# Attention pass: value weighting moved to GpSimd, score copy moved to ScalarE, separate buffers for the one-hot gaps, output projection split in two

A Trainium2 kernel in raw Bass, reviewed for correctness before it was run.

## The reference

~~~python
import numpy as np
import jax
import jax.numpy as jnp
def _softmax(x, axis=-1):
    return jax.nn.softmax(x, axis=axis)
def _gelu(x):
    return jax.nn.gelu(x, approximate=True)
def _silu(x):
    return jax.nn.silu(x)
def _sigmoid(x):
    return jax.nn.sigmoid(x)
def _layernorm(x, axis=-1, eps=1e-05):
    m = jnp.mean(x, axis=axis, keepdims=True)
    v = jnp.var(x, axis=axis, keepdims=True)
    return (x - m) / jnp.sqrt(v + eps)
def _scatter_add(tgt, idx, src, axis=0):
    return tgt.at[idx].add(src)
def _segment_sum(src, seg, n):
    return jax.ops.segment_sum(src, seg, n)
kernel_name = 'mk_gnn_preln_d2_gnn_r32_5655b1'
def setup_inputs(seed: int=0):
    np.random.seed(seed)
    _w = jnp.asarray
    def _rec_inputs():
        import jax
        import jax.numpy as jnp
        _gk = jax.random.key(seed)
        x = -0.0003713 + 1 * jax.random.normal(jax.random.fold_in(_gk, 1), (50000, 256), jnp.float32)
        _s = jax.random.randint(jax.random.fold_in(_gk, 2), (12500,), 0, 50000, jnp.int32)
        _d = jax.random.randint(jax.random.fold_in(_gk, 3), (12500,), 0, 50000, jnp.int32)
        _loop = jnp.arange(50000, dtype=jnp.int32)
        src = jnp.concatenate([_s, _d, _loop])
        dst = jnp.concatenate([_d, _s, _loop])
        _o = jnp.argsort(dst, stable=True)
        src = src[_o]
        dst = dst[_o]
        return (x, src, dst)
    x, src, dst = _rec_inputs()
    def _L0_gnn_setup():
        import jax, jax.numpy as jnp
        import numpy as np
        N = 50000
        E = 25000
        DIM = 256
        H = 8
        D = DIM // H
        key = jax.random.key(seed)
        ks = jax.random.split(key, 12)
        s = 1.0 / np.sqrt(DIM)
        return {'x': jax.random.normal(ks[0], (N, DIM), dtype=jnp.float32), 'Wq': jax.random.normal(ks[1], (DIM, DIM), dtype=jnp.float32) * s, 'bq': jax.random.normal(ks[2], (DIM,), dtype=jnp.float32) * 0.01, 'Wk': jax.random.normal(ks[3], (DIM, DIM), dtype=jnp.float32) * s, 'bk': jax.random.normal(ks[4], (DIM,), dtype=jnp.float32) * 0.01, 'Wv': jax.random.normal(ks[5], (DIM, DIM), dtype=jnp.float32) * s, 'bv': jax.random.normal(ks[6], (DIM,), dtype=jnp.float32) * 0.01, 'Wo': jax.random.normal(ks[7], (DIM, DIM), dtype=jnp.float32) * s, 'bo': jax.random.normal(ks[8], (DIM,), dtype=jnp.float32) * 0.01, 'src': jax.random.randint(ks[9], (E,), 0, N, dtype=jnp.int32), 'dst': jax.random.randint(ks[10], (E,), 0, N, dtype=jnp.int32)}
    _L0_gnn_all = _L0_gnn_setup()
    _L0_gnn_in = {k: v for k, v in _L0_gnn_all.items() if k in ('Wq', 'bq', 'Wk', 'bk', 'Wv', 'bv', 'Wo', 'bo')}
    del _L0_gnn_all
    def _L1_gnn_setup():
        import jax, jax.numpy as jnp
        import numpy as np
        N, E, D, L = (50000, 50000, 256, 3)
        EPS = 1e-05
        key = jax.random.key(seed)
        ks = jax.random.split(key, 10)
        x = jax.random.normal(ks[0], (N, D), dtype=jnp.float32)
        edge_index = jax.random.randint(ks[1], (2, E), 0, N, dtype=jnp.int32)
        mask_embed = jax.random.normal(ks[2], (D,), dtype=jnp.float32)
        s = 1.0 / np.sqrt(D)
        Wl = jax.random.normal(ks[3], (L, D, D), dtype=jnp.float32) * s
        Wr = jax.random.normal(ks[4], (L, D, D), dtype=jnp.float32) * s
        b = jax.random.normal(ks[5], (L, D), dtype=jnp.float32) * 0.01
        gamma = 1.0 + 0.1 * jax.random.normal(ks[6], (L, D), dtype=jnp.float32)
        beta = 0.1 * jax.random.normal(ks[7], (L, D), dtype=jnp.float32)
        rmean = 0.1 * jax.random.normal(ks[8], (L, D), dtype=jnp.float32)
        rvar = 0.5 + jax.random.uniform(ks[9], (L, D), dtype=jnp.float32)
        return {'x': x, 'edge_index': edge_index, 'mask_embed': mask_embed, 'Wl': Wl, 'Wr': Wr, 'b': b, 'gamma': gamma, 'beta': beta, 'rmean': rmean, 'rvar': rvar}
    _L1_gnn_all = _L1_gnn_setup()
    _L1_gnn_in = {k: v for k, v in _L1_gnn_all.items() if k in ('mask_embed', 'Wl', 'Wr', 'b', 'gamma', 'beta', 'rmean', 'rvar')}
    del _L1_gnn_all
    return {'x': x, 'src': src, 'dst': dst, 'L0_gnn_Wq': _L0_gnn_in['Wq'], 'L0_gnn_bq': _L0_gnn_in['bq'], 'L0_gnn_Wk': _L0_gnn_in['Wk'], 'L0_gnn_bk': _L0_gnn_in['bk'], 'L0_gnn_Wv': _L0_gnn_in['Wv'], 'L0_gnn_bv': _L0_gnn_in['bv'], 'L0_gnn_Wo': _L0_gnn_in['Wo'], 'L0_gnn_bo': _L0_gnn_in['bo'], 'L1_gnn_mask_embed': _L1_gnn_in['mask_embed'], 'L1_gnn_Wl': _L1_gnn_in['Wl'], 'L1_gnn_Wr': _L1_gnn_in['Wr'], 'L1_gnn_b': _L1_gnn_in['b'], 'L1_gnn_gamma': _L1_gnn_in['gamma'], 'L1_gnn_beta': _L1_gnn_in['beta'], 'L1_gnn_rmean': _L1_gnn_in['rmean'], 'L1_gnn_rvar': _L1_gnn_in['rvar']}
def reference(x, src, dst, L0_gnn_Wq, L0_gnn_bq, L0_gnn_Wk, L0_gnn_bk, L0_gnn_Wv, L0_gnn_bv, L0_gnn_Wo, L0_gnn_bo, L1_gnn_mask_embed, L1_gnn_Wl, L1_gnn_Wr, L1_gnn_b, L1_gnn_gamma, L1_gnn_beta, L1_gnn_rmean, L1_gnn_rvar):
    import jax
    import jax.numpy as jnp
    def _L0_gnn_ref(x, Wq, bq, Wk, bk, Wv, bv, Wo, bo, src, dst):
        import jax, jax.numpy as jnp
        import numpy as np
        N = 50000
        E = 25000
        DIM = 256
        H = 8
        D = DIM // H
        q = (x @ Wq.T + bq).reshape(N, H, D)
        k = (x @ Wk.T + bk).reshape(N, H, D)
        v = (x @ Wv.T + bv).reshape(N, H, D)
        scores = jnp.einsum('ehd,ehd->eh', q[src], k[dst]) / jnp.sqrt(jnp.float32(D))
        smax = jax.ops.segment_max(scores, dst, num_segments=N)
        e = jnp.exp(scores - smax[dst])
        ssum = jax.ops.segment_sum(e, dst, num_segments=N)
        probs = e / ssum[dst]
        out = jax.ops.segment_sum(v[src] * probs[:, :, None], dst, num_segments=N)
        out = out.reshape(N, DIM)
        return out @ Wo.T + bo
    def _L1_gnn_ref(x, edge_index, mask_embed, Wl, Wr, b, gamma, beta, rmean, rvar):
        import jax, jax.numpy as jnp
        import numpy as np
        N, E, D, L = (50000, 50000, 256, 3)
        EPS = 1e-05
        src, dst = (edge_index[0], edge_index[1])
        h = x.at[0].set(mask_embed)
        deg = jax.ops.segment_sum(jnp.ones((src.shape[0],), h.dtype), dst, num_segments=N)
        deg = jnp.maximum(deg, 1.0)[:, None]
        for i in range(L):
            agg = jax.ops.segment_sum(h[src], dst, num_segments=N) / deg
            z = agg @ Wl[i] + b[i] + h @ Wr[i]
            z = (z - rmean[i]) * jax.lax.rsqrt(rvar[i] + EPS) * gamma[i] + beta[i]
            if i != L - 1:
                z = jax.nn.relu(z)
            z = z + h
            h = z
        return h
    edge_index = jnp.stack([src, dst])
    h = jnp.maximum(_layernorm(x, axis=-1), 0.0)
    x = x + _L0_gnn_ref(h, L0_gnn_Wq, L0_gnn_bq, L0_gnn_Wk, L0_gnn_bk, L0_gnn_Wv, L0_gnn_bv, L0_gnn_Wo, L0_gnn_bo, src, dst)
    h = jnp.maximum(_layernorm(x, axis=-1), 0.0)
    x = x + _L1_gnn_ref(h, edge_index, L1_gnn_mask_embed, L1_gnn_Wl, L1_gnn_Wr, L1_gnn_b, L1_gnn_gamma, L1_gnn_beta, L1_gnn_rmean, L1_gnn_rvar)
    return x
_drawn_inputs = setup_inputs
def setup_inputs(seed=0):
    import zlib
    import numpy as np
    out = dict(_drawn_inputs(seed))
    spreads = {}
    factors = {'L0_gnn_bq': 64.0,
     'L0_gnn_bk': 64.0,
     'L0_gnn_bv': 8.0,
     'L0_gnn_bo': 8.0,
     'L1_gnn_mask_embed': 8.0,
     'L1_gnn_b': 8.0}
    for name, (base, spread) in spreads.items():
        noise = np.random.default_rng([zlib.crc32(name.encode()), seed]).standard_normal(out[name].shape)
        drawn = base * np.exp(spread * noise) if base else spread * noise
        out[name] = jnp.asarray(drawn.astype(out[name].dtype))
    for name, factor in factors.items():
        out[name] = (out[name] * factor).astype(out[name].dtype)
    return out
~~~

## The kernel before

This version passed the check below.

Parts that the change does not touch are left out, as marked.

~~~python
from contextlib import ExitStack
import concourse.bass as bass
from concourse import mybir
F32 = mybir.dt.float32
F32R = mybir.dt.float32r
I32 = mybir.dt.int32
ALU = mybir.AluOpType
ACT = mybir.ActivationFunctionType
AX = mybir.AxisListType
P = 128
QT = 4
BODY = 2 * QT
SKIP = 1 << 20
NEG = 1.0e30
EPS = 1e-5
class Plan:
    def __init__(self, n, e, d, heads):
        self.N, self.E, self.D, self.H = n, e, d, heads
        self.hd = d // heads
        self.C = d // P
        self.turns = -(-n // (P * BODY))
        self.NT = self.turns * BODY
# ... lines 23 to 30 left out
def quad_rows(t, base, cols=None):
    v = t[bass.ds(base, QT * P), :] if cols is None else t[bass.ds(base, QT * P), cols[0]:cols[1]]
    return v.rearrange("(t p) d -> p t d", p=P)
def ragged(table, base, rows, tile):
    full, rest = rows // P, rows % P
    out = []
# ... lines 37 to 41 left out
def constants(nc, ctx, pl):
    c = {}
    for name, shape, dt in (("ident", [P, P], F32), ("ones", [P, P], F32), ("iota", [P, QT, P], F32),
# ... lines 45 to 47 left out
        c[name] = ctx.enter_context(nc.sbuf_tensor(name, shape, dt))
# ... lines 49 to 57 left out
def edge_tables(nc, pl, con, src, dst, link_dram, idx_out, pay_out):
    EC, NT = pl.EC, pl.NT
    with ExitStack() as ctx:
        def sb(n, s, d=F32):
            return ctx.enter_context(nc.sbuf_tensor(n, s, d))
        def sem(n):
            return ctx.enter_context(nc.semaphore(n))
# ... lines 65 to 73 left out
        ps_row = ctx.enter_context(nc.psum_tensor("ps_row", [P, 512], F32))
        ps_col = ctx.enter_context(nc.psum_tensor("ps_col", [P, 512], F32))
# ... lines 76 to 81 left out
        def _(sp):
            sp.wait_ge(padded, 1)
            flat = lambda a, n: a.rearrange("(p c) -> p c", c=n)
            sp.dma_start(dst_i[0:1, 1:EC + 2], flat(dst[0:EC + 1], EC + 1)).then_inc(edges_in, 16)
            mid = dst[EC - 1:EC - 1 + (P - 2) * EC]
            sp.dma_start(dst_i[1:P - 1, 0:EC], flat(mid, EC)).then_inc(edges_in, 16)
            with nc.allow_non_contiguous_dma("the two neighbours past a partition's edges"):
                tail = dst[2 * EC - 1:2 * EC - 1 + (P - 3) * EC].rearrange("(p c) -> p c", c=EC)
                sp.dma_start(dst_i[1:P - 2, EC:EC + 2], tail[:, 0:2]).then_inc(edges_in, 16)
                at = (P - 1) * EC - 1
                sp.dma_start(dst_i[P - 2:P - 1, EC:EC + 2], flat(dst[at:at + 2], 2)).then_inc(edges_in, 16)
            sp.dma_start(dst_i[P - 1:P, 0:pl.e_tail + 1],
                         flat(dst[(P - 1) * EC - 1:pl.E], pl.e_tail + 1)).then_inc(edges_in, 16)
            sp.dma_start(src_i[0:P - 1, :], flat(src[0:(P - 1) * EC], EC)).then_inc(edges_in, 16)
            sp.dma_start(src_i[P - 1:P, 0:pl.e_tail],
                         flat(src[(P - 1) * EC:pl.E], pl.e_tail)).then_inc(edges_in, 16)
            sp.wait_ge(padded, 2)
            sp.dma_start(link_dram.rearrange("(p t) w -> p (t w)", p=P),
# ... lines 100 to 102 left out
        def _(pool):
            nc.gpsimd.iota(iota_i[:], pattern=[[1, P]], base=0, channel_multiplier=0)
            nc.gpsimd.iota(e_i[:], pattern=[[1, EC]], base=0, channel_multiplier=EC).then_inc(pool_ready, 1)
            nc.gpsimd.memset(con["ones"][:], 1.0)
            nc.gpsimd.memset(con["eps"][:], EPS)
# ... lines 108 to 112 left out
        def _(pe):
# ... lines 114 to 119 left out
            pe.wait_ge(sums_ready, 1)
            nc.tensor.matmul(ps_row[0:1, 0:3], con["ones"][:, 0:1], sums[:], start=True, stop=True).then_inc(sums_up, 1)
        @block.vector
        def _(dve):
# ... lines 124 to 128 left out
            V = nc.vector
# ... lines 130 to 185 left out
def project(nc, pl, con, x, weights, biases, qv_dram, ks_dram, link_dram, idx, pay):
    D, C, H, hd = pl.D, pl.C, pl.H, pl.hd
    KW = D + H
    with ExitStack() as ctx:
        def sb(n, s, d=F32):
            return ctx.enter_context(nc.sbuf_tensor("proj_" + n, s, d))
        def ps(n):
            return ctx.enter_context(nc.psum_tensor("proj_" + n, [P, 512], F32))
        def sem(n):
            return ctx.enter_context(nc.semaphore("proj_" + n))
# ... lines 196 to 199 left out
        BR = 32
# ... lines 201 to 228 left out
        def _(sp):
# ... lines 230 to 232 left out
            for m, b in enumerate(biases[:2]):
                sp.dma_start(bias[:, m * D:(m + 1) * D],
                             b.rearrange("(o d) -> o d", o=1).to_broadcast([P, D])).then_inc(w_in, 16)
            sp.wait_ge(x_clear, 1)
            for r in (0, BR):
# ... lines 238 to 339 left out
        def _(act):
            n = 0
            for m in range(3):
                for c in range(C):
                    for r in range(C):
                        act.wait_ge(w_up, n + 1)
                        nc.scalar.copy(wT[:, r, m * D + c * P:m * D + (c + 1) * P], psT[n % 2][:, 0:P]).then_inc(w_ready, 1)
                        n += 1
            act.wait_ge(w_ready, 3 * C * C)
# ... lines 349 to 351 left out
            nc.scalar.copy(v_bias_rows[0:BR, :], v_bias[0:BR, :])
            nc.scalar.copy(v_bias_hi[:], v_bias[:]).then_inc(w_hi_ready, 1)
            act.sem_inc(h_free_of_x, 2)
            act.sem_inc(v_kept, 2)
            def deviation(i, u):
                act.wait_ge(var, 2 * i + u + 1)
                nc.scalar.activation(sd[:, u, :], mv[:, u, :, 1], ACT.Sqrt, bias=con["eps"][:, 0:1]).then_inc(std, 1)
            def normalize(i, k):
                u, t, n = k // QT, k % QT, i * BODY + k
# ... lines 361 to 369 left out
            def keep(i, k):
                n = i * BODY + k
                act.wait_ge(hT_up, n + 3)
                act.wait_ge(qkv_up, n + 1)
                nc.scalar.copy(hT_hi[:, k % 2, :], psT[k % 2][:, 0:D]).then_inc(hT_hi_ready, 1)
            def keep_v(i, k):
                u, t, n = k // QT, k % QT, i * BODY + k
                if t == 0:
                    act.wait_ge(qv_out[u], i * 32 + 32)
                act.wait_ge(qkv_up, n + 3)
                nc.scalar.copy(qv[u][:, t, D:2 * D], psV[k % 2][:, 0:D]).then_inc(v_kept, 1)
            deviation(0, 0)
            def turn(i, first, end):
# ... lines 383 to 400 left out
        def _(dve):
            V = nc.vector
# ... lines 403 to 437 left out
            def collect(i, k):
# ... lines 439 to 442 left out
                V.tensor_tensor(qv[u][:, t, 0:D], psQK[b][:, 0:D], bias[:, 0:D], ALU.add)
                V.tensor_tensor(ks[u][:, t, 0:D], psQK[b][:, D:2 * D], bias[:, D:2 * D], ALU.add).then_inc(qkv_read, 1)
                dve.wait_ge(qkv_read, n + 3)
                V.tensor_tensor(prod[:], qv[u][:, t, 0:D], ks[u][:, t, 0:D], ALU.mult).then_inc(prod_ready, 1)
# ... lines 447 to 469 left out
def attend(nc, pl, con, x, w_out, b_out, qv_dram, ks_dram, link_dram, mask_embed, x1_dram, h_dram):
    D, C, H, hd, NT = pl.D, pl.C, pl.H, pl.hd, pl.NT
    KW, QH = D + H, QT * H
    SCALE = float(hd) ** -0.5
    PAIR = 2 * D
    with ExitStack() as ctx:
        def sb(n, s, d=F32):
            return ctx.enter_context(nc.sbuf_tensor("att_" + n, s, d))
        def ps(n):
            return ctx.enter_context(nc.psum_tensor("att_" + n, [P, 512], F32))
        def sem(n):
            return ctx.enter_context(nc.semaphore("att_" + n))
        wraw, wT, bias = sb("wo_raw", [P, C, D]), sb("woT", [P, C, D]), sb("bo", [P, D])
        rows = [sb(f"rows{u}", [P, QT, 2 * D]) for u in range(2)]
        ks = [sb(f"ksn{u}", [P, QT, KW]) for u in range(2)]
        xs = [sb(f"xs{u}", [P, QT, D]) for u in range(2)]
        vs = [sb(f"vs{u}", [P, QT, D]) for u in range(2)]
        hot = [sb(f"hot{u}", [P, QT, P]) for u in range(2)]
        lidx, ldst = sb("lidx", [P, 2, QT], I32), sb("ldst", [P, 2, QT])
        hotT = sb("hotT", [P, QT, P])
        prod, pv = sb("prod", [P, QT, D]), sb("pv", [P, QT, D])
        slot_sc = sb("slot_sc", [P, 3, QT, H])
        tsc = sb("tsc", [QH, 3, P])
        same, cut = sb("same", [QH, P + 1]), sb("cut", [QH, P + 1])
        top, fwd, bwd = sb("top", [QH, P]), sb("fwd", [QH, P]), sb("bwd", [QH, P])
# ... lines 495 to 516 left out
        dif_ready, ex_ready, tp_ready, pr_ready = sem("dif_ready"), sem("ex_ready"), sem("tp_ready"), sem("pr_ready")
        own_up, own_read, pself_half, pself_ready, vself_ready = (
            sem("own_up"), sem("own_read"), sem("pself_half"), sem("pself_ready"), sem("vself_ready"))
        bias_added, x1_ready, stats, var, std, rs, norm, h_ready = (
            sem("bias_added"), sem("x1_ready"), sem("stats"), sem("var"), sem("std"), sem("rs"), sem("norm"), sem("h_ready"))
        tp_up = sem("tp_up")
        k_up, prod_ready, pv_ready, g_up, o_ready, o_up, oT_ready, p_up = (
            sem("k_up"), sem("prod_ready"), sem("pv_ready"), sem("g_up"), sem("o_ready"), sem("o_up"),
            sem("oT_ready"), sem("p_up"))
        mask_out = sem("mask_out")
        passed = sem("passed")
        block = ctx.enter_context(nc.Block())
        last = pl.turns - 1
        quads = 2 * pl.turns
        def later(count):
            return not isinstance(count, int) or count > 0
        def before(i, u):
            return (i, 0) if u else (i - 1, 1)
        def after(i, u):
            return (i + 1, 0) if u else (i, 1)
        def exists(i, u):
            return not isinstance(i, int) or 0 <= 2 * i + u < quads
        def steps(eng, body):
# ... lines 540 to 551 left out
        def _(sp):
            for c in range(C):
                sp.dma_start(wraw[:, c, :], w_out[c * P:(c + 1) * P, :]).then_inc(setup_in, 16)
            sp.dma_start(bias[:], b_out.rearrange("(o d) -> o d", o=1).to_broadcast([P, D])).then_inc(setup_in, 16)
            sp.dma_start(con["links"][:], link_dram.rearrange("(p t) w -> p t w", p=P)).then_inc(setup_in, 16)
            sp.wait_ge(bufs_clear, 1)
# ... lines 558 to 611 left out
        def _(pool):
# ... lines 613 to 616 left out
            nc.gpsimd.tensor_copy(con["dloc"][:], con["links"][:, :, 1]).then_inc(table_ready, 1)
            pool.wait_ge(table_ready, 1)
            pool.wait_ge(bufs_clear, 1)
            bound = pool.to_reg(pl.NP - 1)
            def mark(i, u):
                q = 2 * i + u
                if later(2 * q - 2):
                    pool.wait_ge(g_up, 2 * q - 2)
                nc.gpsimd.tensor_copy(lidx[:, u, :], con["links"][:, bass.ds(i * BODY + u * QT, QT), 0])
                nc.gpsimd.tensor_copy(ldst[:, u, :], con["dloc"][:, bass.ds(i * BODY + u * QT, QT)]).then_inc(staged, 1)
                pool.wait_ge(staged, q + 1)
                nc.gpsimd.tensor_tensor(hot[u][:], con["iota"][:], ldst[:, u, :].to_broadcast([P, QT, P]),
                                        ALU.subtract).then_inc(gap_ready, 1)
            def gather(i, u):
                for t in range(QT):
                    nc.gpsimd.indirect_dma_start(
                        out=rows[u][:, t, :], out_offset=None, in_=qv_dram[:, :],
                        in_offset=bass.IndirectOffsetOnAxis(ap=lidx[:, u, t:t + 1], axis=0),
                        bounds_check=bound, oob_is_err=False).then_inc(rows_in[u], 16)
            def weigh_own(i, u):
                q = 2 * i + u
                pool.wait_ge(vs_in[u], i * 16 + 16)
                if later(2 * q):
                    pool.wait_ge(o_ready, 2 * q)
                pool.wait_ge(pself_ready, q + 1)
                nc.gpsimd.tensor_tensor(vself[:].rearrange("p t (h d) -> p (t h) d", h=H),
# ... lines 643 to 648 left out
                    ins = nc.gpsimd.tensor_tensor(xs[u][:, t, :], xs[u][:, t, :], bias[:], ALU.add)
                ins.then_inc(bias_added, 1)
            for u in range(2):
                mark(0, u)
                gather(0, u)
            def step(i, u):
                if exists(i + 1, u):
                    mark(i + 1, u)
                weigh_own(i, u)
                if exists(i + 1, u):
                    gather(i + 1, u)
                add_bias(i, u)
            steps(pool, step)
        @where(block.tensor, con, True)
        def _(pe):
# ... lines 664 to 670 left out
            def expand(i, u):
                q = 2 * i + u
                pe.wait_ge(hot_ready, q + 1)
                if later(2 * q - 4):
                    pe.wait_ge(oT_ready, 2 * q - 4)
                for t in range(QT):
                    ins = nc.tensor.transpose(ps_T[:, t * P:(t + 1) * P], hot[u][:, t, :], con["ident"][:])
# ... lines 678 to 692 left out
            def turn_scores(i, u):
# ... lines 694 to 697 left out
                for a in range(3):
                    ins = nc.tensor.transpose(ps_sm[0:QH, a * P:(a + 1) * P],
                                              slot_sc[:, a, :, :].rearrange("p t h -> p (t h)"), con["ident"][:])
                ins.then_inc(sc_up, 1)
            def turn_shares(i, u):
                q = 2 * i + u
# ... lines 704 to 710 left out
            def own_shares(i, u):
                pe.wait_ge(pr_ready, 2 * i + u + 1)
                for t in range(QT):
                    ins = nc.tensor.matmul(ps_sm[:, t * 32:t * 32 + 2 * H + 1], hot[u][:, t, :], fin[:, t, :],
                                           start=True, stop=True)
                ins.then_inc(own_up, 1)
            def sum_links(i, u):
# ... lines 718 to 720 left out
                for j in range(2):
                    pe.wait_ge(pv_ready, 2 * q + j + 1)
                    for t in (2 * j, 2 * j + 1):
                        ins = nc.tensor.matmul(ps_g[j][:, (t % 2) * D:(t % 2 + 1) * D], hot[u][:, t, :], pv[:, t, :],
                                               start=True, stop=True)
                    ins.then_inc(g_up, 1)
            def turn_o(i, u):
                q = 2 * i + u
                for j in range(2):
                    if j:
                        pe.wait_ge(oT_ready, 2 * q + 1)
                    pe.wait_ge(o_ready, 2 * q + j + 1)
                    for t in (2 * j, 2 * j + 1):
                        for c in range(C):
                            at = (t % 2) * D + c * P
                            ins = nc.tensor.transpose(ps_T[:, at:at + P], o[:, t, c * P:(c + 1) * P], con["ident"][:])
                    ins.then_inc(o_up, 1)
            def project_out(i, u):
                q = 2 * i + u
                if later(q):
                    pe.wait_ge(x1_ready, q)
                for j in range(2):
                    pe.wait_ge(oT_ready, 2 * q + j + 1)
                    for t in (2 * j, 2 * j + 1):
                        for c in range(C):
                            ins = nc.tensor.matmul(ps_p[j][:, (t % 2) * D:(t % 2 + 1) * D], oT[:, t, c * P:(c + 1) * P],
                                                   wT[:, c, :], start=(c == 0), stop=(c == C - 1))
                    ins.then_inc(p_up, 1)
            expand(0, 0)
            expand_loops(0).then_inc(tp_up, 1)
            turn_scores(0, 0)
            expand(0, 1)
            def step(i, u):
                if exists(*before(i, u)):
                    turn_o(*before(i, u))
                    project_out(*before(i, u))
                turn_shares(i, u)
                own_shares(i, u)
                sum_links(i, u)
                if exists(*after(i, u)):
                    turn_scores(*after(i, u))
                if exists(i + 1, u):
                    expand(i + 1, u)
            steps(pe, step)
            turn_o(last, 1)
            project_out(last, 1)
        @where(block.scalar, con, True)
        def _(act):
            for n in range(C * C):
                c, r = n // C, n % C
                act.wait_ge(w_up, n + 1)
                nc.scalar.copy(wT[:, r, c * P:(c + 1) * P], ps_T[:, 0:P]).then_inc(w_ready, 1)
            def finish_hot(i, u):
                q = 2 * i + u
                gap = hot[u][:].rearrange("p t e -> p (t e)")
                act.wait_ge(gap_ready, q + 1)
                nc.scalar.activation(gap, gap, ACT.Square).then_inc(square_ready, 1)
                act.wait_ge(square_ready, q + 1)
                nc.scalar.activation(gap, gap, ACT.Relu, bias=con["ones"][:, 0:1], scale=-1.0).then_inc(hot_ready, 1)
            def keep_hot(i, u):
                q = 2 * i + u
                act.wait_ge(hot_up, q + 1)
                if later(q):
                    act.wait_ge(tp_up, q)
                nc.scalar.copy(hotT[:].rearrange("p t e -> p (t e)"), ps_T[:, :]).then_inc(hotT_ready, 1)
            def exponent(i, u):
                act.wait_ge(dif_ready, 2 * i + u + 1)
                nc.scalar.activation(ex[:], dif[:], ACT.Exp, scale=SCALE).then_inc(ex_ready, 1)
            def keep_o(i, u):
                q = 2 * i + u
                if later(2 * q):
                    act.wait_ge(p_up, 2 * q)
                for j in range(2):
                    act.wait_ge(o_up, 2 * q + j + 1)
                    nc.scalar.copy(pair(oT, j).rearrange("p t d -> p (t d)"), ps_T[:, 0:PAIR]).then_inc(oT_ready, 1)
            def deviation(i, u):
                act.wait_ge(var, 2 * i + u + 1)
                nc.scalar.activation(sd[:], mv[:, :, 1], ACT.Sqrt, bias=con["eps"][:, 0:1]).then_inc(std, 1)
            def normalize(i, u):
                act.wait_ge(norm, 2 * i + u + 1)
                act.wait_ge(h_out[u], i * 16 + 16)
                for t in range(QT):
                    ins = nc.scalar.activation(ho[u][:, t, :], x1[u][:, t, :], ACT.Relu,
                                               bias=nmr[:, u, t:t + 1], scale=rstd[:, u, t:t + 1])
                ins.then_inc(h_ready, 1)
            for u in range(2):
                finish_hot(0, u)
                keep_hot(0, u)
            def step(i, u):
                exponent(i, u)
                if exists(*before(i, u)):
                    keep_o(*before(i, u))
                if exists(i - 1, u):
                    normalize(i - 1, u)
                if exists(i + 1, u):
                    finish_hot(i + 1, u)
                    keep_hot(i + 1, u)
                if exists(*before(i, u)):
                    deviation(*before(i, u))
            steps(act, step)
            keep_o(last, 1)
# ... lines 822 to 825 left out
        def _(dve):
            V = nc.vector
            dve.wait_ge(setup_in, 16 * (C + 2))
            V.memset(same[:, 0:1], 0.0)
            V.memset(same[:, P:P + 1], 0.0)
            V.memset(fin[:], 1.0).then_inc(passed, 1)
            dve.wait_ge(passed, 1)
            STEPS = 10
            count = [0]
            def then(ins, q):
                count[0] += 1
                ins.then_inc(soft, 1)
                dve.wait_ge(soft, q * STEPS + count[0])
            def scores(i, u):
                q = 2 * i + u
                dve.wait_ge(rows_in[u], i * (16 * QT) + 16 * QT)
                dve.wait_ge(staged, q + 1)
                if later(q):
                    dve.wait_ge(sc_up, q)
                V.tensor_copy(slot_sc[:, 2, :, :], ldst[:, u, :].to_broadcast([P, QT, H]))
                for j in range(2):
# ... lines 847 to 850 left out
                dve.sem_inc(k_read, 1)
                V.tensor_reduce(slot_sc[:, 0, :, :].rearrange("p t h -> p (t h)"),
                                prod[:].rearrange("p t (h d) -> p (t h) d", h=H), AX.X, ALU.add)
            def maxima(i, u):
                q = 2 * i + u
                count[0] = 0
                dve.wait_ge(sc_up, q + 1)
                then(V.tensor_copy(tsc[:], ps_sm[0:QH, 0:3 * P].rearrange("p (a s) -> p a s", a=3)), q)
                V.tensor_tensor(top[:], tsc[:, 0, :], tsc[:, 1, :], ALU.max)
                then(V.tensor_tensor(same[:, 1:P], tsc[:, 2, 1:P], tsc[:, 2, 0:P - 1], ALU.is_equal), q)
                then(V.tensor_scalar(cut[:], same[:], -1.0, NEG, ALU.add, ALU.mult), q)
                V.tensor_tensor_scan(fwd[:], cut[:, 0:P], top[:], 0.0, ALU.add, ALU.max)
                then(V.tensor_tensor_scan(bwd[:, ::-1], cut[:, 1:P + 1][:, ::-1], top[:, ::-1], 0.0, ALU.add, ALU.max), q)
                then(V.tensor_tensor(fwd[:], fwd[:], bwd[:], ALU.max), q)
                V.tensor_tensor(dif[:, 0, :], tsc[:, 0, :], fwd[:], ALU.subtract)
                V.tensor_tensor(dif[:, 1, :], tsc[:, 1, :], fwd[:], ALU.subtract).then_inc(dif_ready, 1)
            def shares(i, u):
                q = 2 * i + u
# ... lines 869 to 880 left out
            def take_loops(q):
                V.tensor_copy(slot_sc[:, 1, :, :].rearrange("p t h -> p (t h)"),
                              ps_sm[:, 3 * QH:4 * QH]).then_inc(score_ready, 1)
            def back(i, u):
                q = 2 * i + u
                dve.wait_ge(tp_up, q + 2)
                V.tensor_copy(pr[:].rearrange("p t h -> p (t h)"), ps_sm[:, 0:QH])
                V.tensor_copy(fin[:, :, 0:H], ps_sm[:, QH:2 * QH].rearrange("p (t h) -> p t h", h=H))
                if exists(*after(i, u)):
                    take_loops(q + 1)
                V.tensor_copy(fin[:, :, H:2 * H],
                              ps_sm[:, 2 * QH:3 * QH].rearrange("p (t h) -> p t h", h=H)).then_inc(pr_ready, 1)
            def weigh(i, u):
                q = 2 * i + u
                dve.wait_ge(pr_ready, q + 1)
                if later(2 * q):
                    dve.wait_ge(g_up, 2 * q)
                for t in range(QT):
                    ins = V.tensor_tensor(pv[:, t, :].rearrange("p (h d) -> p h d", h=H),
                                          rows[u][:, t, D:2 * D].rearrange("p (h d) -> p h d", h=H),
                                          pr[:, t, :].to_broadcast([P, H, hd]), ALU.mult)
                    if t % 2:
                        ins.then_inc(pv_ready, 1)
            def settle(i, u):
                q = 2 * i + u
                dve.wait_ge(own_up, q + 1)
                V.tensor_copy(own[:], ps_sm[:, 0:QT * 32].rearrange("p (t w) -> p t w", t=QT)[:, :, 0:2 * H + 1]
                              ).then_inc(own_read, 1)
                dve.wait_ge(own_read, q + 1)
# ... lines 910 to 915 left out
            def join(i, u):
# ... lines 917 to 920 left out
                for j in range(2):
                    dve.wait_ge(g_up, 2 * q + j + 1)
                    V.tensor_tensor(pair(o, j), bank(ps_g[j]), pair(vself, j), ALU.add).then_inc(o_ready, 1)
            def residual(i, u):
# ... lines 925 to 927 left out
                for j in range(2):
                    dve.wait_ge(p_up, 2 * q + j + 1)
                    ins = V.tensor_tensor(pair(x1[u], j), pair(xs[u], j), bank(ps_p[j]), ALU.add)
                ins.then_inc(x1_ready, 1)
# ... lines 932 to 952 left out
            def step(i, u):
# ... lines 954 to 956 left out
                if exists(i - 1, u):
                    shift(i - 1, u)
                shares(i, u)
                if exists(*after(i, u)):
                    scores(*after(i, u))
                back(i, u)
                weigh(i, u)
                if exists(*before(i, u)):
                    residual(*before(i, u))
                settle(i, u)
                if exists(*before(i, u)):
                    layer_norm(*before(i, u))
            steps(dve, step)
# ... lines 970 to 982 left out
def lend(nc, signals, taken):
    if len(taken) == len(signals):
        signals.append(nc.alloc_semaphore(f"shared_{len(signals)}"))
    taken.append(signals[len(taken)])
    return taken[-1]
def edge_pass(nc, pl, con, signals, tag, kind, table, width, row_dram, ks_dram=None, top_dram=None, scores=None):
    D, H, hd, EC = pl.D, pl.H, pl.hd, pl.EC
    SCALE = float(hd) ** -0.5
    RW = row_dram.shape[1]
    with ExitStack() as ctx:
        def sb(n, s, d=F32):
            return ctx.enter_context(nc.sbuf_tensor(f"{tag}_{n}", s, d))
        def ps(n):
            return ctx.enter_context(nc.psum_tensor(f"{tag}_{n}", [P, 512], F32))
# ... lines 997 to 1004 left out
        fetched, put = nc.alloc_semaphore(f"{tag}_fetched"), nc.alloc_semaphore(f"{tag}_put")
# ... lines 1006 to 1060 left out
        def _(pe):
            with pe.Fori(0, EC) as i:
# ... lines 1063 to 1073 left out
                else:
                    pe.wait_ge(done, reached(i, 8 if kind == "weigh" else 5))
                    nc.tensor.matmul(p_a[:, 0:width], same[:], val[:] if kind == "weigh" else rows[:, 0:width],
                                     start=True, stop=True).then_inc(done, 1)
        @where(block.scalar, con, False)
        def _(act):
            if kind == "weigh":
                with act.Fori(0, EC) as i:
                    act.wait_ge(done, reached(i, 6))
                    nc.scalar.activation(s8[:], s8[:], ACT.Exp, scale=SCALE).then_inc(done, 1)
        @where(block.vector, con, False)
        def _(dve):
            V = nc.vector
# ... lines 1087 to 1091 left out
            def body(i):
# ... lines 1093 to 1098 left out
                then(V.tensor_copy(dstf[:], idst[:]))
                V.tensor_copy(wide[:], dstf[:].to_broadcast([P, P])).then_inc(done, 1)
                dve.wait_ge(done, reached(i, 4))
                then(V.tensor_scalar(same[:], p_d[:, 0:P], dstf[:, 0:1], None, ALU.is_equal))
# ... lines 1103 to 1141 left out
def general_attend(nc, pl, con, signals, x, w_out, b_out, qv_dram, ks_dram, mask_embed, top, acc, x1_dram, h_dram):
    D, C, H, hd = pl.D, pl.C, pl.H, pl.hd
    W = acc.shape[1]
    with ExitStack() as ctx:
        scores = ctx.enter_context(nc.sbuf_tensor("edge_scores", [P, pl.EC * H], F32))
# ... lines 1147 to 1150 left out
    with ExitStack() as ctx:
        def sb(n, s, d=F32):
            return ctx.enter_context(nc.sbuf_tensor("gen_" + n, s, d))
# ... lines 1154 to 1160 left out
        ps_t = ctx.enter_context(nc.psum_tensor("gen_ps_t", [P, 512], F32))
        ps_p = ctx.enter_context(nc.psum_tensor("gen_ps_p", [P, 512], F32))
        setup_in, clear, w_up, w_ready = sem("setup_in"), sem("clear"), sem("w_up"), sem("w_ready")
        done, dve_step, loaded, stored, passed = sem("done"), sem("dve_step"), sem("loaded"), sem("stored"), sem("passed")
        STEPS, PER = 10, 6
# ... lines 1166 to 1170 left out
        def _(sp):
            for c in range(C):
                sp.dma_start(wraw[:, c, :], w_out[c * P:(c + 1) * P, :]).then_inc(setup_in, 16)
            sp.dma_start(bias[:], b_out.rearrange("(o d) -> o d", o=1).to_broadcast([P, D])).then_inc(setup_in, 16)
            sp.wait_ge(clear, 1)
            def tile(i, rows):
                sp.wait_ge(done, reached(i, 0))
                sp.dma_start(at[:], acc[bass.ds(i * P, P), :]).then_inc(loaded, 16)
                sp.dma_start(xt[0:rows, :], x[bass.ds(i * P, rows), :]).then_inc(loaded, 16)
                sp.wait_ge(loaded, i * 32 + 32)
                sp.sem_inc(done, 1)
# ... lines 1182 to 1221 left out
        def _(act):
            for n in range(C * C):
                c, rr = n // C, n % C
                act.wait_ge(w_up, n + 1)
                nc.scalar.copy(wT[:, rr, c * P:(c + 1) * P], ps_t[:, 0:P]).then_inc(w_ready, 1)
            def tile(i):
                act.wait_ge(done, reached(i, 6))
                nc.scalar.activation(sd[:], mv[:, 1:2], ACT.Sqrt, bias=con["eps"][:, 0:1]).then_inc(done, 1)
                act.wait_ge(done, reached(i, 8))
                nc.scalar.activation(h[:], x1[:], ACT.Relu, bias=nmr[:, 0:1], scale=rstd[:, 0:1]).then_inc(done, 1)
            with act.Fori(0, whole) as i:
                tile(i)
# ... lines 1234 to 1236 left out
        def _(dve):
            V = nc.vector
# ... lines 1239 to 1243 left out
            def tile(i):
# ... lines 1245 to 1254 left out
                V.tensor_tensor(o[:].rearrange("p (h d) -> p h d", h=H), at[:, 0:D].rearrange("p (h d) -> p h d", h=H),
                                r[:].to_broadcast([P, H, hd]), ALU.mult).then_inc(done, 1)
                dve.wait_ge(done, reached(i, 3))
                V.tensor_copy(oT[:], ps_t[:, 0:D]).then_inc(done, 1)
                dve.wait_ge(done, reached(i, 5))
                then(V.tensor_tensor(x1[:], xt[:], bias[:], ALU.add))
# ... lines 1261 to 1274 left out
            tiles = whole + (rest > 0)
            dve.wait_ge(done, reached(tiles - 1, STEPS))
            V.reciprocal(con["inv_deg"][:], con["deg"][:])
    clear_signals(nc, signals)
def aggregate(nc, pl, con, signals, layer, wl, wr, b, gamma, beta, rmean, rvar, h_in, h_next, x1_dram, sum_dram, out):
    D, C, NT = pl.D, pl.C, pl.NT
    final = out is not None
    with ExitStack() as ctx:
# ... lines 1283 to 1285 left out
        def sb(n, s, d=F32):
            return ctx.enter_context(nc.sbuf_tensor(name(n), s, d))
        def ps(n):
            return ctx.enter_context(nc.psum_tensor(name(n), [P, 512], F32))
        def sem(n):
            if n.startswith("rows_in"):
                return nc.alloc_semaphore(f"agg_{name(n)}")
# ... lines 1293 to 1317 left out
        PAIRS = BODY // 2
# ... lines 1319 to 1321 left out
        def _(sp):
# ... lines 1323 to 1325 left out
            for j, v in enumerate((b, gamma, beta, rmean, rvar)):
                sp.dma_start(par[:, j, :], v.to_broadcast([P, D])).then_inc(par_in, 16)
            for u in range(2):
                sp.sem_inc(res_out[u], 16)
# ... lines 1330 to 1360 left out
        def _(pool):
# ... lines 1362 to 1366 left out
            def fetch(i, u):
                q = 2 * i + u
                pool.wait_ge(a_up, 2 * q + 2)
                nc.gpsimd.tensor_copy(lidx[:, u, :], con["links"][:, bass.ds(i * BODY + u * QT, QT), 0])
                nc.gpsimd.tensor_copy(ldst[:, u, :], con["dloc"][:, bass.ds(i * BODY + u * QT, QT)]).then_inc(staged, 1)
                pool.wait_ge(staged, q + 1)
                nc.gpsimd.tensor_tensor(hot[u][:], con["iota"][:], ldst[:, u, :].to_broadcast([P, QT, P]),
# ... lines 1374 to 1398 left out
        def _(pe):
            pe.wait_ge(weights_ready, 1)
            pe.sem_inc(a_up, 4)
            def up(i, j):
# ... lines 1403 to 1411 left out
                if j % 2 == 0:
                    pe.wait_ge(hot_ready, q + 1)
                    pe.wait_ge(rows_in[u], i * (16 * QT) + 16 * QT)
                for t in range(2):
# ... lines 1416 to 1448 left out
        def _(act):
            act.wait_ge(par_in, 16 * (2 * C + 5))
            nc.scalar.activation(g[:], par[:, 4, :], ACT.Sqrt, bias=con["eps"][:, 0:1]).then_inc(std_ready, 1)
            act.wait_ge(folded, 1)
            nc.scalar.copy(wl_hi[:], wls[:])
            nc.scalar.copy(wr_hi[:], wrs[:]).then_inc(hi_ready, 1)
            def keep(i, j):
                m, b = i * PAIRS + j, j % 2
                act.wait_ge(h_up, m + 1)
                act.wait_ge(z_up, m + 1)
                nc.scalar.copy(hT_hi[:, b, :], ps_h[b][:, :])
                nc.scalar.copy(hT[:, b, :], ps_h[b][:, :]).then_inc(hT_hi_ready, 1)
                act.wait_ge(sum_ready, m + 3)
                nc.scalar.copy(aT_hi[:, b, :], aT[:, b, :]).then_inc(aT_hi_ready, 1)
            def finish_hot(i, u):
                q = 2 * i + u
                gap = hot[u][:].rearrange("p t e -> p (t e)")
                act.wait_ge(gap_ready, q + 1)
                nc.scalar.activation(gap, gap, ACT.Square).then_inc(square_ready, 1)
                act.wait_ge(square_ready, q + 1)
                nc.scalar.activation(gap, gap, ACT.Relu, bias=con["ones"][:, 0:1], scale=-1.0).then_inc(hot_ready, 1)
            def turn(i, end):
                for j in range(PAIRS):
# ... lines 1472 to 1481 left out
        def _(dve):
            V = nc.vector
# ... lines 1484 to 1571 left out
def program(nc, x, src, dst, Wq, bq, Wk, bk, Wv, bv, Wo, bo, mask_embed, Wl, Wr, b, gamma, beta, rmean, rvar, out):
    N, D = x.shape
    pl = Plan(N, src.shape[0], D, 8)
    KW = D + pl.H
    qv = nc.dram_tensor("qv_rows", (pl.NP, 2 * D), F32, kind="Internal").ap()
    ks = nc.dram_tensor("k_rows", (pl.NP, KW), F32, kind="Internal").ap()
    links = nc.dram_tensor("link_table", (P * pl.NT, 2), I32, kind="Internal").ap()
    x1 = nc.dram_tensor("x1_rows", (pl.NP, D), F32, kind="Internal").ap()
    hbuf = [nc.dram_tensor(f"h_rows{j}", (pl.NP, D), F32, kind="Internal").ap() for j in range(2)]
    top = nc.dram_tensor("top_rows", (pl.NP, pl.H), F32, kind="Internal").ap()
    acc = nc.dram_tensor("sum_rows", (pl.NP, D + pl.H + 8), F32, kind="Internal").ap()
    with ExitStack() as ctx:
        con = constants(nc, ctx, pl)
        with ExitStack() as edges:
            idx = edges.enter_context(nc.sbuf_tensor("edge_rows", [P, pl.EB], I32))
            pay = edges.enter_context(nc.sbuf_tensor("edge_pay", [P, pl.EB, 2], I32))
# ... lines 1588 to 1592 left out
        L = Wl.shape[0]
# ... lines 1594 to 1600 left out
INPUTS = ['x', 'src', 'dst', 'L0_gnn_Wq', 'L0_gnn_bq', 'L0_gnn_Wk', 'L0_gnn_bk', 'L0_gnn_Wv', 'L0_gnn_bv',
          'L0_gnn_Wo', 'L0_gnn_bo', 'L1_gnn_mask_embed', 'L1_gnn_Wl', 'L1_gnn_Wr', 'L1_gnn_b', 'L1_gnn_gamma',
          'L1_gnn_beta', 'L1_gnn_rmean', 'L1_gnn_rvar']
def kernel(**inputs):
# ... lines 1605 to 1609 left out
    for name in INPUTS:
        a = np.ascontiguousarray(inputs[name])
        arrays[f"in_{name}"] = a
        args.append(nc.dram_tensor(f"in_{name}", a.shape, mybir.dt.from_np(a.dtype), kind="ExternalInput").ap())
    out = nc.dram_tensor("out_x", inputs["x"].shape, F32, kind="ExternalOutput").ap()
# ... lines 1615 to 1618 left out
~~~

## The change

The change takes work off VectorE in the link attention pass. The products of gathered values and shares go to GpSimd, and the copy of the transposed scores out of PSUM goes to ScalarE. Separate `gap` buffers let GpSimd prepare the next one-hot tile before the current `hot` tile is released. The output projection is issued in halves, so that the share transposes run while ScalarE is still copying the second half of `oT`.

~~~diff
--- before.py
+++ after.py
@@ -484,8 +484,9 @@
         ks = [sb(f"ksn{u}", [P, QT, KW]) for u in range(2)]
         xs = [sb(f"xs{u}", [P, QT, D]) for u in range(2)]
         vs = [sb(f"vs{u}", [P, QT, D]) for u in range(2)]
         hot = [sb(f"hot{u}", [P, QT, P]) for u in range(2)]
+        gap = [sb(f"gap{u}", [P, QT, P]) for u in range(2)]
         lidx, ldst = sb("lidx", [P, 2, QT], I32), sb("ldst", [P, 2, QT])
         hotT = sb("hotT", [P, QT, P])
         prod, pv = sb("prod", [P, QT, D]), sb("pv", [P, QT, D])
         slot_sc = sb("slot_sc", [P, 3, QT, H])
@@ -519,8 +520,9 @@
             sem("own_up"), sem("own_read"), sem("pself_half"), sem("pself_ready"), sem("vself_ready"))
         bias_added, x1_ready, stats, var, std, rs, norm, h_ready = (
             sem("bias_added"), sem("x1_ready"), sem("stats"), sem("var"), sem("std"), sem("rs"), sem("norm"), sem("h_ready"))
         tp_up = sem("tp_up")
+        tsc_ready = sem("tsc_ready")
         k_up, prod_ready, pv_ready, g_up, o_ready, o_up, oT_ready, p_up = (
             sem("k_up"), sem("prod_ready"), sem("pv_ready"), sem("g_up"), sem("o_ready"), sem("o_up"),
             sem("oT_ready"), sem("p_up"))
         mask_out = sem("mask_out")
@@ -619,21 +621,32 @@
             pool.wait_ge(bufs_clear, 1)
             bound = pool.to_reg(pl.NP - 1)
             def mark(i, u):
                 q = 2 * i + u
-                if later(2 * q - 2):
-                    pool.wait_ge(g_up, 2 * q - 2)
+                if later(q - 1):
+                    pool.wait_ge(hot_ready, q - 1)
                 nc.gpsimd.tensor_copy(lidx[:, u, :], con["links"][:, bass.ds(i * BODY + u * QT, QT), 0])
                 nc.gpsimd.tensor_copy(ldst[:, u, :], con["dloc"][:, bass.ds(i * BODY + u * QT, QT)]).then_inc(staged, 1)
                 pool.wait_ge(staged, q + 1)
-                nc.gpsimd.tensor_tensor(hot[u][:], con["iota"][:], ldst[:, u, :].to_broadcast([P, QT, P]),
+                nc.gpsimd.tensor_tensor(gap[u][:], con["iota"][:], ldst[:, u, :].to_broadcast([P, QT, P]),
                                         ALU.subtract).then_inc(gap_ready, 1)
             def gather(i, u):
                 for t in range(QT):
                     nc.gpsimd.indirect_dma_start(
                         out=rows[u][:, t, :], out_offset=None, in_=qv_dram[:, :],
                         in_offset=bass.IndirectOffsetOnAxis(ap=lidx[:, u, t:t + 1], axis=0),
                         bounds_check=bound, oob_is_err=False).then_inc(rows_in[u], 16)
+            def weigh(i, u):
+                q = 2 * i + u
+                pool.wait_ge(pr_ready, q + 1)
+                if later(2 * q):
+                    pool.wait_ge(g_up, 2 * q)
+                for t in range(QT):
+                    ins = nc.gpsimd.tensor_tensor(pv[:, t, :].rearrange("p (h d) -> p h d", h=H),
+                                                  rows[u][:, t, D:2 * D].rearrange("p (h d) -> p h d", h=H),
+                                                  pr[:, t, :].to_broadcast([P, H, hd]), ALU.mult)
+                    if t % 2:
+                        ins.then_inc(pv_ready, 1)
             def weigh_own(i, u):
                 q = 2 * i + u
                 pool.wait_ge(vs_in[u], i * 16 + 16)
                 if later(2 * q):
@@ -651,8 +664,9 @@
             for u in range(2):
                 mark(0, u)
                 gather(0, u)
             def step(i, u):
+                weigh(i, u)
                 if exists(i + 1, u):
                     mark(i + 1, u)
                 weigh_own(i, u)
                 if exists(i + 1, u):
@@ -734,56 +748,67 @@
                         for c in range(C):
                             at = (t % 2) * D + c * P
                             ins = nc.tensor.transpose(ps_T[:, at:at + P], o[:, t, c * P:(c + 1) * P], con["ident"][:])
                     ins.then_inc(o_up, 1)
-            def project_out(i, u):
+            def project_out(i, u, j):
                 q = 2 * i + u
                 if later(q):
                     pe.wait_ge(x1_ready, q)
-                for j in range(2):
-                    pe.wait_ge(oT_ready, 2 * q + j + 1)
-                    for t in (2 * j, 2 * j + 1):
-                        for c in range(C):
-                            ins = nc.tensor.matmul(ps_p[j][:, (t % 2) * D:(t % 2 + 1) * D], oT[:, t, c * P:(c + 1) * P],
-                                                   wT[:, c, :], start=(c == 0), stop=(c == C - 1))
-                    ins.then_inc(p_up, 1)
+                pe.wait_ge(oT_ready, 2 * q + j + 1)
+                for t in (2 * j, 2 * j + 1):
+                    for c in range(C):
+                        ins = nc.tensor.matmul(ps_p[j][:, (t % 2) * D:(t % 2 + 1) * D], oT[:, t, c * P:(c + 1) * P],
+                                               wT[:, c, :], start=(c == 0), stop=(c == C - 1))
+                ins.then_inc(p_up, 1)
             expand(0, 0)
             expand_loops(0).then_inc(tp_up, 1)
             turn_scores(0, 0)
             expand(0, 1)
             def step(i, u):
                 if exists(*before(i, u)):
                     turn_o(*before(i, u))
-                    project_out(*before(i, u))
+                    project_out(*before(i, u), 0)
                 turn_shares(i, u)
+                if exists(*before(i, u)):
+                    project_out(*before(i, u), 1)
                 own_shares(i, u)
                 sum_links(i, u)
                 if exists(*after(i, u)):
                     turn_scores(*after(i, u))
                 if exists(i + 1, u):
                     expand(i + 1, u)
             steps(pe, step)
             turn_o(last, 1)
-            project_out(last, 1)
+            project_out(last, 1, 0)
+            project_out(last, 1, 1)
         @where(block.scalar, con, True)
         def _(act):
             for n in range(C * C):
                 c, r = n // C, n % C
                 act.wait_ge(w_up, n + 1)
                 nc.scalar.copy(wT[:, r, c * P:(c + 1) * P], ps_T[:, 0:P]).then_inc(w_ready, 1)
             def finish_hot(i, u):
                 q = 2 * i + u
-                gap = hot[u][:].rearrange("p t e -> p (t e)")
+                flat = lambda v: v[:].rearrange("p t e -> p (t e)")
                 act.wait_ge(gap_ready, q + 1)
-                nc.scalar.activation(gap, gap, ACT.Square).then_inc(square_ready, 1)
+                nc.scalar.activation(flat(gap[u]), flat(gap[u]), ACT.Square).then_inc(square_ready, 1)
                 act.wait_ge(square_ready, q + 1)
-                nc.scalar.activation(gap, gap, ACT.Relu, bias=con["ones"][:, 0:1], scale=-1.0).then_inc(hot_ready, 1)
+                if later(2 * q - 2):
+                    act.wait_ge(g_up, 2 * q - 2)
+                nc.scalar.activation(flat(hot[u]), flat(gap[u]), ACT.Relu, bias=con["ones"][:, 0:1], scale=-1.0
+                                     ).then_inc(hot_ready, 1)
             def keep_hot(i, u):
                 q = 2 * i + u
                 act.wait_ge(hot_up, q + 1)
                 if later(q):
                     act.wait_ge(tp_up, q)
                 nc.scalar.copy(hotT[:].rearrange("p t e -> p (t e)"), ps_T[:, :]).then_inc(hotT_ready, 1)
+            def keep_scores(i, u):
+                q = 2 * i + u
+                act.wait_ge(sc_up, q + 1)
+                if later(q):
+                    act.wait_ge(dif_ready, q)
+                nc.scalar.copy(tsc[:].rearrange("p a s -> p (a s)"), ps_sm[0:QH, 0:3 * P]).then_inc(tsc_ready, 1)
             def exponent(i, u):
                 act.wait_ge(dif_ready, 2 * i + u + 1)
                 nc.scalar.activation(ex[:], dif[:], ACT.Exp, scale=SCALE).then_inc(ex_ready, 1)
             def keep_o(i, u):
@@ -802,17 +827,21 @@
                 for t in range(QT):
                     ins = nc.scalar.activation(ho[u][:, t, :], x1[u][:, t, :], ACT.Relu,
                                                bias=nmr[:, u, t:t + 1], scale=rstd[:, u, t:t + 1])
                 ins.then_inc(h_ready, 1)
-            for u in range(2):
-                finish_hot(0, u)
-                keep_hot(0, u)
+            finish_hot(0, 0)
+            keep_hot(0, 0)
+            keep_scores(0, 0)
+            finish_hot(0, 1)
+            keep_hot(0, 1)
             def step(i, u):
                 exponent(i, u)
                 if exists(*before(i, u)):
                     keep_o(*before(i, u))
                 if exists(i - 1, u):
                     normalize(i - 1, u)
+                if exists(*after(i, u)):
+                    keep_scores(*after(i, u))
                 if exists(i + 1, u):
                     finish_hot(i + 1, u)
                     keep_hot(i + 1, u)
                 if exists(*before(i, u)):
@@ -829,9 +858,9 @@
             V.memset(same[:, 0:1], 0.0)
             V.memset(same[:, P:P + 1], 0.0)
             V.memset(fin[:], 1.0).then_inc(passed, 1)
             dve.wait_ge(passed, 1)
-            STEPS = 10
+            STEPS = 9
             count = [0]
             def then(ins, q):
                 count[0] += 1
                 ins.then_inc(soft, 1)
@@ -853,10 +882,9 @@
                                 prod[:].rearrange("p t (h d) -> p (t h) d", h=H), AX.X, ALU.add)
             def maxima(i, u):
                 q = 2 * i + u
                 count[0] = 0
-                dve.wait_ge(sc_up, q + 1)
-                then(V.tensor_copy(tsc[:], ps_sm[0:QH, 0:3 * P].rearrange("p (a s) -> p a s", a=3)), q)
+                dve.wait_ge(tsc_ready, q + 1)
                 V.tensor_tensor(top[:], tsc[:, 0, :], tsc[:, 1, :], ALU.max)
                 then(V.tensor_tensor(same[:, 1:P], tsc[:, 2, 1:P], tsc[:, 2, 0:P - 1], ALU.is_equal), q)
                 then(V.tensor_scalar(cut[:], same[:], -1.0, NEG, ALU.add, ALU.mult), q)
                 V.tensor_tensor_scan(fwd[:], cut[:, 0:P], top[:], 0.0, ALU.add, ALU.max)
@@ -883,25 +911,16 @@
                               ps_sm[:, 3 * QH:4 * QH]).then_inc(score_ready, 1)
             def back(i, u):
                 q = 2 * i + u
                 dve.wait_ge(tp_up, q + 2)
+                if later(2 * q):
+                    dve.wait_ge(pv_ready, 2 * q)
                 V.tensor_copy(pr[:].rearrange("p t h -> p (t h)"), ps_sm[:, 0:QH])
                 V.tensor_copy(fin[:, :, 0:H], ps_sm[:, QH:2 * QH].rearrange("p (t h) -> p t h", h=H))
                 if exists(*after(i, u)):
                     take_loops(q + 1)
                 V.tensor_copy(fin[:, :, H:2 * H],
                               ps_sm[:, 2 * QH:3 * QH].rearrange("p (t h) -> p t h", h=H)).then_inc(pr_ready, 1)
-            def weigh(i, u):
-                q = 2 * i + u
-                dve.wait_ge(pr_ready, q + 1)
-                if later(2 * q):
-                    dve.wait_ge(g_up, 2 * q)
-                for t in range(QT):
-                    ins = V.tensor_tensor(pv[:, t, :].rearrange("p (h d) -> p h d", h=H),
-                                          rows[u][:, t, D:2 * D].rearrange("p (h d) -> p h d", h=H),
-                                          pr[:, t, :].to_broadcast([P, H, hd]), ALU.mult)
-                    if t % 2:
-                        ins.then_inc(pv_ready, 1)
             def settle(i, u):
                 q = 2 * i + u
                 dve.wait_ge(own_up, q + 1)
                 V.tensor_copy(own[:], ps_sm[:, 0:QT * 32].rearrange("p (t w) -> p t w", t=QT)[:, :, 0:2 * H + 1]
@@ -959,9 +978,8 @@
                 shares(i, u)
                 if exists(*after(i, u)):
                     scores(*after(i, u))
                 back(i, u)
-                weigh(i, u)
                 if exists(*before(i, u)):
                     residual(*before(i, u))
                 settle(i, u)
                 if exists(*before(i, u)):
~~~

## The check

The check is the build for the chip, then a run in the instruction-level simulator with its race detector on. The run must end, and the outputs must be finite and agree with the reference within bounds. The ways it can end:

A. it passes
B. a data race: two accesses to the same memory (SBUF, PSUM or DRAM) that nothing orders, a PSUM bank conflict among them
C. a semaphore race: a wait that different increments can meet, or an increment or clear that is not ordered with a wait and can change what the wait sees
D. deadlock or hang: instructions wait on each other for ever, whether the build finds the cycle, the simulator stops, or the run times out
E. NaN or inf turns up in an output or on the way
F. wrong values: finite, but they differ from the reference by more than the check allows
G. a read of memory that was never written or still holds another tile's data, or an access out of bounds
H. the build refuses the kernel: no space, an operand or instruction that the hardware rules do not allow, or a check of the builder such as low-precision accumulation
I. the chip stops the program with an error

## The review, before the run

Quads are numbered q = 2i+u, and buffers indexed by `u` return two quads later.

**Least trusted place: `rows[u]` and `lidx[u]` on GpSimd.** The old `mark` waited for `g_up`, which also protected the gathered rows, the indices and `ldst`. It now waits only for `hot_ready >= q-1`, which by itself covers only `gap[u]`.
- Step q runs `weigh(q)`, `mark(q+2)`, `weigh_own(q)`, `gather(q+2)`. `weigh(q)` waits for `pr_ready >= q+1`.
- VectorE raises `pr_ready` in `back(q)`, after `scores(q)` waited for `rows_in[u]` and read `ldst[u]`. So the old gather has landed and its indices and `ldst` are free before `mark(q+2)` rewrites them. The same chain orders the DMA's writes before `weigh(q)` reads `rows[u]`.
- `gather(q+2)` overwrites the rows that `weigh(q)` reads on the same engine. Between them, `mark(q+2)` executes `pool.wait_ge(staged, q + 1)` with its own q. That increment belongs to a GpSimd instruction after `weigh(q)`, so completion in order covers the reads. The passing version already relied on this for the `lidx` copy, which has no increment of its own.
- Increments of `rows_in[u]` for the next gather cannot reach the earlier wait, by the same chain.

**`gap` and `hot`.** `gap[u]` goes GpSimd, `gap_ready`, Square, `square_ready`, Relu, `hot_ready`, then GpSimd again. The Relu into `hot[u]` waits for `g_up >= 2q-2`, which means `sum_links(q-2)`, the last reader, is done. Quads 0 and 1 skip the wait correctly.

**`pv` and `pr`.** `weigh(q)` waits for `g_up >= 2q` before writing `pv`, and increments `pv_ready` twice. `sum_links` waits for 2q+j+1. `back(q)` waits for `pv_ready >= 2q` before rewriting `pr`. These are safe.

**`tsc` and the `ps_sm` bank.** `keep_scores(q)` waits for `sc_up`. `maxima` waits for `tsc_ready >= q+1`. Reuse of `tsc` is covered by `dif_ready >= q`, and by `turn_scores(q)` following `turn_shares(q-1)`.
- The Trainium skill's PSUM page says that even two reads by different engines collide in one bank and quadrant, so VectorE's other reads matter.
- `settle(q-1)` must precede `turn_scores(q)`, because their columns overlap in a version that passed. The next read, `back(q)`, follows `turn_shares(q)`, which follows shares, exponent and `maxima(q)`, and so the copy.
- The hidden waits of `turn_scores` and `turn_shares` are inferred from this.

**`soft` count.** One `then` left `maxima`. Ten per quad had to match the old `STEPS`, so nine matches the new one. No wait on `soft` by another engine is visible.

**Projection halves.** Each half waits for its own `oT_ready` value and writes its own bank. `p_up` still rises twice per quad. `keep_o(q)` waits for 2q, and `expand(q+2)` waits for `oT_ready >= 2q` before reusing `ps_T`. No accumulation group is split.

**Deadlock.**
- Prologue: `keep_scores(0)` needs `turn_scores(0)`, which PE issues before `expand(0,1)`. That `expand` is the one needing the delayed `finish_hot(0,1)`, so there is no cycle.
- Steady state: `keep_scores(q+1)` needs `sum_links(q)`, then GpSimd `weigh(q)`, then `back(q)`, then `turn_shares(q)`. These need only earlier ScalarE work, such as `exponent(q)` and `keep_o(q-1)`.
- `residual(q-1)` needs the second projection half, which precedes `own_shares(q)`; VectorE reaches `settle(q)` afterwards.
- GpSimd's `add_bias(q-1)` now precedes `weigh(q)`. It needs only an earlier `xs` load.
- The last quad issues no extra `keep_scores`.

**Build and values.** The two gap tiles add 4 KiB per partition; the visible attention tiles total well under the limit. One semaphore is added. GpSimd operands are all SBUF, with broadcast forms `weigh_own` already uses. Shapes `[32, 384]` agree, all new tiles are fully written before use, and the arithmetic is unchanged fp32.

Chances: A 87%, B 5%, C 1%, D 3%, E 0.5%, F 1%, G 0.5%, H 2%, I 0%.

Forecast: A

## The result

The version passed the check.

## Which parts matter

Each of these was run through the same check:

- the change without its part at lines 857 to 963 (from `dve.wait_ge(sc_up, q + 1)`) of the kernel before: was refused by the build ("AssertionError: [10] /   line 998, in _: steps(dve, step) /   line 542, in steps: body(0, 0)")

## Why

The version passed, so every ordering the race detector examined held. The reasons below come from the visible lines. Where a line is left out, they are inference.

**`rows[u]` on GpSimd.** Step q runs `weigh(i, u)`, then `mark(i + 1, u)`, `weigh_own(i, u)` and `gather(i + 1, u)`. The gather overwrites the rows that the new `weigh` reads. Between them stands `pool.wait_ge(staged, q + 1)` inside `mark`, on an increment from a GpSimd instruction issued after the products. Had `mark` come before `weigh`, that wait would precede the reads, and no other visible wait would hold the gather back from them. That order was not run.

**`lidx`, `ldst`, `gap`.** `weigh` waits for `pr_ready >= q + 1`. VectorE raises it in `back(q)`, after `scores(q)` waited for the gathered rows and read `ldst`. `gap[u]` is also held by `pool.wait_ge(hot_ready, q - 1)`.

**`pv`, `pr`, `hot`.** `weigh` waits for `g_up >= 2q` before it writes `pv`, and `sum_links` waits for `pv_ready`. At least two of the explicit waits appear to repeat an order that already exists.
- PE passes `sum_links(q-1)`, which waited for `pv_ready = 2q`, before `turn_shares(q)`. `back(q)` waits for the latter through `tp_up`.
- ScalarE's `keep_scores(q+1)` waits for `turn_scores(q+1)`, which PE issues after `sum_links(q)`. The Relu into `hot[u]` for quad q+2 comes later on ScalarE.

Neither wait was left out alone in a run.

**`tsc` and `ps_sm`.** `act.wait_ge(sc_up, q + 1)` precedes the copy, and `dve.wait_ge(tsc_ready, q + 1)` precedes its use. The next overwrite of `tsc` waits for `dif_ready`.

**Place of `keep_scores` on ScalarE.** It stands after `exponent(i, u)` and `keep_o(*before(i, u))`. Placed before `exponent(q)`, it would wait for `turn_scores(q+1)`. That follows `own_shares(q)`, which needs `back(q)`, which needs the exponent. Placed before `keep_o(q-1)`, it would leave PE stopped in the second half of `turn_o`, ahead of `turn_shares(q)`. Either would deadlock; neither was run.

**Projection halves.** `p_up` still rises twice per quad. Each half waits for its own `oT_ready` and writes its own bank.

**The step count.** The single run with a part left out restores the ten `then` calls of the old quad while `STEPS = 9` remains. The build refused it with `AssertionError: [10]` at `steps(dve, step)`, inside `body(0, 0)`. The asserting line is left out, but the printed 10 fits the `count` list compared with `STEPS`. The two edits belong together. Had nothing checked the count, waits of the form `q * STEPS + count[0]` would have drifted from the increments.

That build stopped before simulation. It shows nothing about what two `weigh` routines, or two writers of `tsc`, would have done. The hidden waits in `turn_scores`, `turn_shares`, `join` and `settle` are not shown either.

## On a chip

Speed is open: no run shown times the version, and the Trainium skill's GPSIMD page gives two-input elementwise work on GpSimd as about twice as slow as on VectorE, with their SBUF interfaces shared. The same page warns that consecutive Pool instructions are no barrier between the Q7 cores. By the code, `weigh` stays within its own partitions, and the wait on `staged` stands before the gather, so nothing visible depends on such a barrier.

## The review in hindsight

The review forecast A and was right. The deciding step was the trace of GpSimd's step. It noticed that the old `g_up` wait in `mark` had covered more than `hot`, and then found the `pr_ready` wait and the wait on `staged` that cover `rows[u]`, `lidx` and `ldst` in its place.

Its count of `soft` was borne out. It inferred ten `then` calls per quad from the old `STEPS` and nine from the new. The run with the VectorE part left out printed `[10]` and was refused.

It credited `back`'s `pv_ready` wait and the Relu's `g_up` wait as the guards, without noting that PE's program order appears to give the same order already. That does not affect the forecast.

## What to carry to other kernels

When a wait is replaced by a weaker one, list every buffer the old wait protected, and find for each the line that orders it now. When work moves to another engine, place each new wait in that engine's program order, and check that what it waits for needs nothing later on the same engine. When a step leaves a counted sequence, change the per-trip constant with it: here the build refused a version that had ten steps and a constant of nine.
